# A change to a kernel

A Trainium2 kernel in raw Bass. Each change is traced through the code before it is run; then its result is given, and at the end why.

## The inputs

The reference program's inputs, by name, type and shape:

~~~text
x: float32 [128, 64, 128]
ctx_1024: float32 [128, 64, 128]
mask_BxS2_bf1: bool [128, 64]
g_xattn: float32 [2]
g_ffn: float32 [2]
L0_xattn_Wq: float32 [128, 128]
L0_xattn_bq: float32 [128]
L0_xattn_Wk: float32 [128, 128]
L0_xattn_bk: float32 [128]
L0_xattn_Wv: float32 [128, 128]
L0_xattn_bv: float32 [128]
L0_ffn_gate_w: float32 [32, 128]
L0_ffn_expert_gate: float32 [32, 64, 128]
L0_ffn_expert_up: float32 [32, 64, 128]
L0_ffn_expert_down: float32 [32, 128, 64]
L0_ffn_shared_gate_w: float32 [64, 128]
L0_ffn_shared_up_w: float32 [64, 128]
L0_ffn_shared_down_w: float32 [128, 64]
L1_xattn_Wq: float32 [1024, 128]
L1_xattn_Wkv: float32 [2048, 128]
L1_xattn_Wout: float32 [128, 1024]
L1_xattn_b_out: float32 [128]
L1_ffn_router_w: float32 [8, 128]
L1_ffn_w1: float32 [8, 512, 128]
L1_ffn_b1: float32 [8, 512]
L1_ffn_w2: float32 [8, 128, 512]
L1_ffn_b2: float32 [8, 128]
~~~

## The kernel

This version passes the check below. Parts that the changes do not touch are left out, as marked.

~~~python
from contextlib import ExitStack
import numpy as np
import concourse.bass as bass
from concourse import mybir
F32 = mybir.dt.float32
F32R = mybir.dt.float32r
BF16 = mybir.dt.bfloat16
U8 = mybir.dt.uint8
ALU = mybir.AluOpType
ACT = mybir.ActivationFunctionType
X = mybir.AxisListType.X
P = 128
B, S, D = 128, 64, 128
NT = B * S // P
EPS = 1e-5
def counted(value):
# ... lines 17 to 23 stand in the diff
    sq_in, sq_out = sem("ln_variance_ready"), sem("ln_root_ready")
    def on_vector(dve):
        with dve.Fori(0, NT // 8) as k:
            for u in range(8):
                dve.bn_stats(s.stats[:, bass.ds(k * 8 + u, 1), :], s.x[:, bass.ds(k * 8 + u, 1), :])
        dve.drain()
        mean_even, mean_odd = s.stats[:, :, 1], s.stats[:, :, 4]
        dve.tensor_tensor(s.mean[:, :], mean_even, mean_odd, ALU.add)
        dve.tensor_tensor(s.rstd[:, :], mean_even, mean_odd, ALU.subtract)
        dve.tensor_tensor(s.var[:, :], s.stats[:, :, 2], s.stats[:, :, 5], ALU.add)
        dve.drain()
        dve.tensor_scalar(s.mean[:, :], s.mean[:, :], 0.5, None, ALU.mult)
        dve.tensor_tensor(s.rstd[:, :], s.rstd[:, :], s.rstd[:, :], ALU.mult)
        dve.tensor_scalar(s.var[:, :], s.var[:, :], 1.0 / D, EPS, ALU.mult, ALU.add)
        dve.drain()
        dve.scalar_tensor_tensor(out=s.var[:, :], in0=s.rstd[:, :], scalar=0.25, in1=s.var[:, :],
                                 op0=ALU.mult, op1=ALU.add).then_inc(sq_in, 1)
        dve.wait_ge(sq_out, 1)
        dve.reciprocal(s.rstd[:, :], s.root[:, :])
        dve.drain()
    def on_scalar(act):
        act.wait_ge(sq_in, 1)
        act.activation(s.root[:, :], s.var[:, :], ACT.Sqrt, bias=0.0).then_inc(sq_out, 1)
    return on_vector, on_scalar
def split_on_pool(pool, source, chunks, width, hi, lo, staging, loaded, split):
    for k in range(chunks + 1):
        if k < chunks:
            if counted(k - 1):
                pool.wait_ge(split, k - 1)
            pool.dma_start(staging[:, k % 2, 0:width], source[:, k * width:(k + 1) * width]).then_inc(loaded[k % 2], 16)
        if k:
            c = slice((k - 1) * width, k * width)
            part = staging[:, (k - 1) % 2, 0:width]
            pool.wait_ge(loaded[(k - 1) % 2], 16 * ((k - 1) // 2 + 1))
            pool.tensor_copy(hi[:, c], part)
            pool.drain()
            pool.tensor_tensor(lo[:, c], part, hi[:, c].bitcast(F32), ALU.subtract).then_inc(split, 1)
def normalized(dve, s, z, k, n):
    for t in range(n):
        last = dve.tensor_scalar(z[:, t, :], s.x[:, bass.ds(k + t, 1), :], s.mean[:, bass.ds(k + t, 1)],
                                 s.rstd[:, bass.ds(k + t, 1)], ALU.subtract, ALU.mult)
    return last
def setup(nc, s, a):
    with ExitStack() as ctx:
        loaded = ctx.enter_context(nc.semaphore("loaded"))
        gates = ctx.enter_context(nc.semaphore("gates"))
        block = ctx.enter_context(nc.Block())
        pieces = [(s.x[:, 16 * k:16 * k + 16, :], a["x"][:, 16 * k:16 * k + 16, :]) for k in range(4)]
        pieces += [(s.ident[:, :], a["ident"]), (s.gates[:, 0:2], a["g_xattn"].partition_broadcast(P)),
                   (s.gates[:, 2:4], a["g_ffn"].partition_broadcast(P)), (s.tri[:, :, :], a["tri"])]
        @block.sync
        def _(sp):
            for dst, src in pieces:
                sp.dma_start(dst, src).then_inc(loaded, 16)
            sp.wait_ge(loaded, 16 * len(pieces))
        @block.scalar
        def _(act):
# ... lines 81 to 119 stand in the diff
        ln_vector, ln_scalar = layernorm_statistics(s, sem)
# ... lines 121 to 287 stand in the diff
    dve.tensor_tensor(tmp.larger[:, :, :, :], other, own, ALU.is_gt)
    dve.tensor_tensor(tmp.equal[:, :, :, :], other, own, ALU.is_equal)
    dve.drain()
    dve.tensor_tensor(tmp.equal[:, :, :, :], tmp.equal[:, :, :, :], s.tri[:, :, :].unsqueeze(1).broadcast_to([P, 4, 8, 8]), ALU.mult)
    dve.drain()
    dve.tensor_tensor(tmp.larger[:, :, :, :], tmp.larger[:, :, :, :], tmp.equal[:, :, :, :], ALU.add)
    dve.drain()
    dve.tensor_reduce(tmp.rank[:, :, :], tmp.larger[:, :, :, :], X, ALU.add)
    dve.drain()
    dve.tensor_scalar(tmp.sel[:, :, :], tmp.rank[:, :, :], float(k), None, ALU.is_lt)
    dve.drain()
def experts_0(nc, s, a):
    N, C = NT // 4, 17
    G, U, DN = 0, 2112, 4224
    with ExitStack() as ctx:
        def sb(name, shape, dt=F32):
            return ctx.enter_context(nc.sbuf_tensor("e0_" + name, shape, dt))
        def ps(name, shape, dt=F32):
            return ctx.enter_context(nc.psum_tensor("e0_" + name, shape, dt))
        def sem(name):
            return ctx.enter_context(nc.semaphore("e0_" + name))
# ... lines 309 to 312 left out
        zT = sb("zT", [P, 2, 512])
# ... lines 314 to 326 left out
        out_sum, turned = ps("out_sum", [P, 512]), ps("turned", [P, 512])
        turned_bf = turned[0:96, 0:256].bitcast(BF16)
        loaded, consts = sem("loaded"), sem("consts")
        gate_mm, up_mm, spread_mm, down_mm = sem("gate_mm"), sem("up_mm"), sem("spread_mm"), sem("down_mm")
        gated_ready, raised_ready, hidden_ready = sem("gated_ready"), sem("raised_ready"), sem("hidden_ready")
        yT_ready, y_mm, x_new = sem("yT_ready"), sem("y_mm"), sem("x_new")
        z_ready, zT_mm, zT_hi_ready, zT_ready = sem("z_ready"), sem("zT_mm"), sem("zT_hi_ready"), sem("zT_ready")
        logits_mm, scored_ready, parts_ready = sem("logits_mm"), sem("scored_ready"), sem("parts_ready")
        weights_mm, weights_ready = sem("weights_mm"), sem("weights_ready")
        ln_vector, ln_scalar = layernorm_statistics(s, sem)
        block = ctx.enter_context(nc.Block())
        def rows(j):
# ... lines 339 to 347 left out
        def _(sp):
            for dst, src in small:
                sp.dma_start(dst, src).then_inc(loaded, 16)
            sp.wait_ge(loaded, 16 * len(small))
        @block.tensor
        def _(pe):
            pe.wait_ge(loaded, 16 * len(small))
            pe.wait_ge(consts, 1)
            def turn_z(n):
                pe.wait_ge(z_ready, n + 1)
                if counted(n):
                    pe.wait_ge(weights_ready, n)
                for t in range(4):
                    last = pe.transpose(turned[:, t * P:(t + 1) * P], z[:, t, :], s.ident[:, :])
                last.then_inc(zT_mm, 1)
# ... lines 363 to 393 left out
            def body(i, has_previous, has_next):
# ... lines 395 to 437 left out
            def score(n):
                act.wait_ge(logits_mm, n + 1)
                act.activation(scored[:, :, :], turned[:, 0:P].rearrange("p (t e) -> p t e", t=4), ACT.Sigmoid,
                               bias=0.0).then_inc(scored_ready, 1)
# ... lines 442 to 511 left out
            def update(n):
                dve.wait_ge(y_mm, n + 1)
                xt = s.x[:, bass.ds(4 * n, 4), :]
                dve.scalar_tensor_tensor(out=xt, in0=turned[:, :].rearrange("p (t c) -> p t c", t=4),
                                         scalar=s.gates[:, 2:3], in1=xt, op0=ALU.mult, op1=ALU.add).then_inc(x_new, 1)
# ... lines 517 to 559 left out
def attention_1(nc, s, a):
    N = NT // 2
    SCALE = 64.0 ** -0.5
    with ExitStack() as ctx:
        def sb(name, shape, dt=F32):
            return ctx.enter_context(nc.sbuf_tensor("a1_" + name, shape, dt))
        def ps(name, shape, dt=F32):
            return ctx.enter_context(nc.psum_tensor("a1_" + name, shape, dt))
        def sem(name):
            return ctx.enter_context(nc.semaphore("a1_" + name))
# ... lines 570 to 577 left out
        ctxT, ctx_in = sb("ctxT", [P, 2 * P]), sb("ctx", [P, 2, D])
        c_hi, c_lo = sb("c_hi", [P, 2, 2, D], F32R), sb("c_lo", [P, 2, 2, D], F32R)
        g = sb("g", [P, 16, 2 * P])
        top, den, rden = sb("top", [P, 2, 16]), sb("den", [P, 2, 16]), sb("rden", [P, 2, 16])
        probs = sb("probs", [P, 2, 8 * P])
# ... lines 583 to 587 left out
        scores = ps("scores", [P, 2, 8, 2, S])
        work = ps("work", [P, 2, 512])
        out_sum = ps("out_sum", [P, 512])
        turned = ps("turned", [P, 512])
        loaded, prepared = sem("loaded"), sem("prepared")
        w_mm, w_ready = sem("w_mm"), sem("w_ready")
        ctxT_in, ctx_loaded, c_hi_ready, c_ready = sem("ctxT_in"), sem("ctx_loaded"), sem("c_hi_ready"), sem("c_ready")
        z_ready, zT_mm, zT_hi_ready, zT_ready = sem("z_ready"), sem("zT_mm"), sem("zT_hi_ready"), sem("zT_ready")
        g_mm, g_ready, mask_ready = sem("g_mm"), sem("g_ready"), sem("mask_ready")
        scores_mm, shifted, exped, den_ready, normed = (sem("scores_mm"), sem("shifted"), sem("exped"),
                                                        sem("den_ready"), sem("normed"))
        pT_mm, pT_hi_ready, pT_ready = sem("pT_mm"), sem("pT_hi_ready"), sem("pT_ready")
        u_mm, u_ready, out_mm, yT_ready, y_mm, x_new = (sem("u_mm"), sem("u_ready"), sem("out_mm"), sem("yT_ready"),
                                                        sem("y_mm"), sem("x_new"))
        w_loaded, w_split = [sem("w_loaded_even"), sem("w_loaded_odd")], sem("w_split")
        ln_vector, ln_scalar = layernorm_statistics(s, sem)
        with nc.Block() as block:
# ... lines 605 to 609 left out
            def _(sp):
                for dst, src in small:
                    sp.dma_start(dst, src).then_inc(loaded, 16)
                sp.wait_ge(loaded, 16 * len(small))
            @block.tensor
            def _(pe):
                pe.wait_ge(loaded, 16 * len(small))
                for k in range(8):
                    if counted(k - 1):
                        pe.wait_ge(w_ready, k - 1)
                    left, right = (heads_in, heads_in2) if k < 4 else (gh, gh2)
                    for q in range(4):
                        h = 4 * (k % 4) + q
                        last = pe.matmul(work[:, k % 2, q * D:(q + 1) * D], left[:, h, :], right[:, h, :], start=True, stop=True)
                    last.then_inc(w_mm, 1)
            @block.vector
            def _(dve):
# ... lines 627 to 629 left out
                for k in range(8):
                    c = slice(4 * (k % 4), 4 * (k % 4) + 4)
                    src = work[:, k % 2, :].rearrange("p (h d) -> p h d", d=D)
                    dve.wait_ge(w_mm, k + 1)
                    if k < 4:
                        dve.tensor_copy(m_hi[:, c, :], src)
                        dve.drain()
                        dve.tensor_tensor(m_lo[:, c, :], src, m_hi[:, c, :].bitcast(F32), ALU.subtract).then_inc(w_ready, 1)
                    else:
                        dve.tensor_copy(n_w[:, c, :], src).then_inc(w_ready, 1)
                ln_vector(dve)
            @block.scalar
            def _(act):
                ln_scalar(act)
        block = ctx.enter_context(nc.Block())
        @block.sync
        def _(sp):
            def load(k):
                if counted(2 * k):
                    sp.wait_ge(scores_mm, 2 * k)
                sp.dma_start(ctxT[:, :], a["ctxT"][:, bass.ds(k * (2 * P), 2 * P)]).then_inc(ctxT_in, 16)
                if counted(k):
                    sp.wait_ge(c_ready, k)
                sp.dma_start(ctx_in[:, :, :], a["ctx"][:, bass.ds(2 * k, 2), :]).then_inc(ctx_loaded, 16)
            load(0)
            with sp.Fori(1, N) as k:
                load(k)
        @block.gpsimd
        def _(pool):
            def body(i, has_previous, has_next):
                for t in range(2):
                    pool.wait_ge(den_ready, 2 * i + t + 1)
                    p = probs[:, t, :].rearrange("p (g j) -> p g j", j=S)
                    pool.tensor_tensor(p, p, rden[:, t, :].unsqueeze(2).broadcast_to([P, 16, S]), ALU.mult).then_inc(normed, 1)
            split_on_pool(pool, a["w_moe1"], 8, 1024, s.w_hi, s.w_lo, s.staging, w_loaded, w_split)
            steps(pool, N, body)
        @block.vector
        def _(dve):
            def mask(k):
                m = mask_row[:, bass.ds(k * 256, 256)].rearrange("p (t c) -> p t c", t=2)
                return dve.tensor_scalar(mask_add[:, :, :], m, -1.0, MASKED, ALU.add, ALU.mult).then_inc(mask_ready, 1)
            def low_part(k):
                dve.wait_ge(zT_hi_ready, k + 1)
                dve.tensor_tensor(zT_lo[:, :], turned[:, 0:2 * P], zT_hi[:, :].bitcast(F32), ALU.subtract).then_inc(zT_ready, 1)
            def context_low(k):
                dve.wait_ge(c_hi_ready, k + 1)
                for b in range(2):
                    rows = slice(64 * b, 64 * b + 64)
                    last = dve.tensor_tensor(c_lo[rows, :, b, :], ctx_in[rows, :, :], c_hi[rows, :, b, :].bitcast(F32), ALU.subtract)
                last.then_inc(c_ready, 1)
            def update(k):
                dve.wait_ge(y_mm, k + 1)
                xt = s.x[:, bass.ds(2 * k, 2), :]
                dve.scalar_tensor_tensor(out=xt, in0=turned[:, 0:2 * P].rearrange("p (t c) -> p t c", t=2),
                                         scalar=s.gates[:, 1:2], in1=xt, op0=ALU.mult, op1=ALU.add).then_inc(x_new, 1)
            mask(0)
            normalized(dve, s, z, 0, 2).then_inc(z_ready, 1)
            low_part(0)
            def body(i, has_previous, has_next):
                if has_next:
                    dve.wait_ge(zT_mm, i + 1)
                    normalized(dve, s, z, 2 * i + 2, 2).then_inc(z_ready, 1)
                for t in range(2):
# ... lines 693 to 699 stand in the diff
                            update(i - 1)
                    elif has_next:
                        mask(i + 1)
                        low_part(i + 1)
                context_low(i)
                for t in range(2):
                    dve.wait_ge(exped, 2 * i + t + 1)
                    dve.tensor_reduce(den[:, t, :], probs[:, t, :].rearrange("p (g j) -> p g j", j=S), X, ALU.add)
                    dve.drain()
                    dve.reciprocal(rden[:, t, :], den[:, t, :]).then_inc(den_ready, 1)
                for t in range(2):
                    for half in range(2):
                        c = slice(half * 512, half * 512 + 512)
                        dve.wait_ge(pT_hi_ready, 4 * i + 2 * t + half + 1)
                        dve.tensor_tensor(pT_lo[:, c], scores[:, t, 4 * half:4 * half + 4, :, :].rearrange("p r b j -> p (r b j)"),
                                          pT_hi[:, c].bitcast(F32), ALU.subtract).then_inc(pT_ready, 1)
                    for half in range(2):
                        for b in range(2):
# ... lines 718 to 721 left out
                            at = t * P + b * S
                            dve.tensor_copy(u[:, 8 * half:8 * half + 8, at:at + S],
                                            work[:, b, :].rearrange("p (h i) -> p h i", i=S)).then_inc(u_ready, 1)
# ... lines 725 to 727 left out
        def _(act):
            def high_part(k):
# ... lines 730 to 732 left out
                act.activation(zT_hi[:, :], turned[:, 0:2 * P], ACT.Copy, bias=0.0).then_inc(zT_hi_ready, 1)
            def keep_g(k, chunks):
                for c in chunks:
                    act.wait_ge(g_mm, 8 * k + c + 1)
                    act.activation(g[:, 2 * c:2 * c + 2, :], work[:, c % 2, :].rearrange("p (h i) -> p h i", h=2), ACT.Copy,
                                   bias=0.0).then_inc(g_ready, 1)
            def output_turned(k):
                act.wait_ge(out_mm, k + 1)
                act.activation(yT[:, :], out_sum[:, 0:2 * P], ACT.Identity, bias=b_out[:, 0:1]).then_inc(yT_ready, 1)
            def context_high(k):
# ... lines 743 to 745 left out
                for b in range(2):
                    rows = slice(64 * b, 64 * b + 64)
# ... lines 748 to 751 left out
            def body(i, has_previous, has_next):
# ... lines 753 to 757 left out
                for t in range(2):
                    act.wait_ge(shifted, 2 * i + t + 1)
                    act.activation(probs[:, t, :], probs[:, t, :], ACT.Exp, bias=0.0, scale=SCALE).then_inc(exped, 1)
                    if has_next:
                        keep_g(i + 1, range(4 * t, 4 * t + 4))
                for t in range(2):
                    for half in range(2):
# ... lines 765 to 767 left out
                        act.activation(pT_hi[:, half * 512:half * 512 + 512],
                                       scores[:, t, 4 * half:4 * half + 4, :, :].rearrange("p r b j -> p (r b j)"), ACT.Copy,
                                       bias=0.0).then_inc(pT_hi_ready, 1)
# ... lines 771 to 773 left out
        def _(pe):
            def turn_z(k):
                pe.wait_ge(z_ready, k + 1)
                for t in range(2):
                    last = pe.transpose(turned[:, t * P:(t + 1) * P], z[:, t, :], s.ident[:, :])
                last.then_inc(zT_mm, 1)
            def make_g(k):
                pe.wait_ge(zT_ready, k + 1)
                for c in range(8):
                    if counted(8 * k + c - 1):
                        pe.wait_ge(g_ready, 8 * k + c - 1)
                    for q in range(2):
                        h = 2 * c + q
                        dst = work[:, c % 2, q * 256:q * 256 + 256]
# ... lines 788 to 798 left out
            def body(i, has_previous, has_next):
# ... lines 800 to 802 left out
                for t in range(2):
                    if counted(4 * i - 2 + 2 * t):
                        pe.wait_ge(pT_ready, 4 * i - 2 + 2 * t)
                    for half in range(2):
# ... lines 807 to 809 left out
                        for h in range(8 * half, 8 * half + 8):
                            for b in range(2):
                                at = t * P + b * S
# ... lines 813 to 853 left out
def experts_1(nc, s, a):
    N, C = NT // 4, 32
    LAG = 3
    DOWN = 4096
    with ExitStack() as ctx:
        def sb(name, shape, dt=F32):
            return ctx.enter_context(nc.sbuf_tensor("e1_" + name, shape, dt))
        def ps(name, shape, dt=F32):
            return ctx.enter_context(nc.psum_tensor("e1_" + name, shape, dt))
        def sem(name):
            return ctx.enter_context(nc.semaphore("e1_" + name))
# ... lines 865 to 870 left out
        zT = sb("zT", [P, 2, 512])
# ... lines 872 to 878 left out
        logit, shifted = sb("logit", [P, 4, 8]), sb("shifted", [P, 4, 8])
        total, weights = sb("total", [P, 4]), sb("weights", [P, 2, 4, 8])
        up, sums = ps("up", [P, 4, 512]), ps("sums", [P, 2, 4, D])
        logits_ps, turned = ps("logits", [P, 512]), ps("turned", [P, 512])
        loaded, consts = sem("loaded"), sem("consts")
        up_mm, hidden_ready, down_mm = sem("up_mm"), sem("hidden_ready"), sem("down_mm")
        sums_mm, scaled_ready, added = sem("sums_mm"), sem("scaled_ready"), sem("added")
        x_new, stored = sem("x_new"), sem("stored")
        z_ready, zT_mm, zT_hi_ready, zT_ready = sem("z_ready"), sem("zT_mm"), sem("zT_hi_ready"), sem("zT_ready")
        logits_mm, logits_read, exp_in, exp_out = sem("logits_mm"), sem("logits_read"), sem("exp_in"), sem("exp_out")
        ln_vector, ln_scalar = layernorm_statistics(s, sem)
        block = ctx.enter_context(nc.Block())
# ... lines 891 to 894 left out
        def _(sp):
            for dst, src in small:
                sp.dma_start(dst, src).then_inc(loaded, 16)
            with sp.Fori(0, N) as n:
                sp.wait_ge(x_new, n + 1)
                sp.dma_start(s.out[:, bass.ds(4 * n, 4), :], s.x[:, bass.ds(4 * n, 4), :]).then_inc(stored, 16)
            sp.wait_ge(stored, 16 * N)
        @block.gpsimd
        def _(pool):
            def body(i, has_previous, has_next):
                for u in range(2):
                    n = 2 * i + u
                    for e in range(1, 8):
                        if counted(7 * n + e - 1):
                            pool.wait_ge(added, 7 * n + e - 1)
                        pool.wait_ge(scaled_ready, 8 * n + e + 1)
                        pool.tensor_tensor(acc[:, u, :, :], acc[:, u, :, :], scaled[:, e % 2, :, :], ALU.add).then_inc(added, 1)
            steps(pool, N // 2, body)
# ... lines 913 to 916 left out
            def turn_z(n):
                pe.wait_ge(z_ready, n + 1)
                if counted(n):
                    pe.wait_ge(zT_ready, n)
                for t in range(4):
                    last = pe.transpose(turned[:, t * P:(t + 1) * P], z[:, t, :], s.ident[:, :])
                last.then_inc(zT_mm, 1)
# ... lines 924 to 969 left out
        def _(act):
            ln_scalar(act)
            def high_part(n, u):
                act.wait_ge(zT_mm, n + 1)
                act.activation(zT_hi[:, u, :], turned[:, :], ACT.Copy, bias=0.0)
                act.activation(zT[:, u, :], turned[:, :], ACT.Copy, bias=0.0).then_inc(zT_hi_ready, 1)
            def exponential(n):
                act.wait_ge(exp_in, n + 1)
                act.activation(shifted[:, :, :], shifted[:, :, :], ACT.Exp, bias=0.0).then_inc(exp_out, 1)
            high_part(0, 0)
            exponential(0)
            def body(i, has_previous, has_next):
                for u in range(2):
                    n = 2 * i + u
                    prev, nxt = has_previous or u == 1, has_next or u == 0
                    for q in range(C):
                        act.wait_ge(up_mm, C * n + q + 1)
                        if counted(C * n + q - 3):
                            act.wait_ge(down_mm, C * n + q - 3)
                        act.activation(hidden[:, q % 4, :], up[:, q % 4, :], ACT.Gelu, bias=b1[:, q:q + 1]).then_inc(hidden_ready, 1)
                        if q == 8 and nxt:
                            high_part(n + 1, 1 - u)
                        if q == 24 and nxt:
                            exponential(n + 1)
            steps(act, N // 2, body)
        @block.vector
        def _(dve):
# ... lines 997 to 1015 left out
            def route(n):
# ... lines 1017 to 1021 left out
                dve.tensor_tensor(shifted[:, :, :], logit[:, :, :], total[:, :].unsqueeze(2).broadcast_to([P, 4, 8]),
                                  ALU.subtract).then_inc(exp_in, 1)
            def weigh(n, u):
                dve.wait_ge(exp_out, n + 1)
                dve.tensor_tensor(shifted[:, :, :], shifted[:, :, :], tmp.sel[:, :, :], ALU.mult)
                dve.drain()
                dve.tensor_reduce(total[:, :], shifted[:, :, :], X, ALU.add)
                dve.drain()
                dve.reciprocal(total[:, :], total[:, :])
                dve.drain()
                dve.tensor_tensor(weights[:, u, :, :], shifted[:, :, :], total[:, :].unsqueeze(2).broadcast_to([P, 4, 8]), ALU.mult)
                dve.drain()
            def scale(n, e, u):
                dve.wait_ge(down_mm, C * n + 4 * e + 4)
                dst = scaled[:, e % 2, :, :]
# ... lines 1037 to 1039 left out
                else:
                    dst = acc[:, u, :, :]
                dve.tensor_tensor(dst, sums[:, e % 2, :, :], weights[:, u, :, e].unsqueeze(2).broadcast_to([P, 4, D]),
                                  ALU.mult).then_inc(scaled_ready, 1)
            def update(n, u):
                dve.wait_ge(added, 7 * n + 7)
                xt = s.x[:, bass.ds(4 * n, 4), :]
                dve.scalar_tensor_tensor(out=xt, in0=acc[:, u, :, :], scalar=s.gates[:, 3:4], in1=xt, op0=ALU.mult,
                                         op1=ALU.add).then_inc(x_new, 1)
# ... lines 1049 to 1052 left out
            def body(i, has_previous, has_next):
# ... lines 1054 to 1074 left out
def build(nc, a, out):
    s = Shared()
    s.out = out
    with ExitStack() as ctx:
        def sb(name, shape, dt=F32):
            return ctx.enter_context(nc.sbuf_tensor(name, shape, dt))
        s.x = sb("x_sb", [P, NT, D])
        s.ident, s.gates, s.tri = sb("ident_sb", [P, P]), sb("gates_sb", [P, 4]), sb("tri_sb", [P, 8, 8])
        s.stats, s.mean, s.var = sb("ln_stats", [P, NT, 6]), sb("ln_mean", [P, NT]), sb("ln_var", [P, NT])
        s.root, s.rstd = sb("ln_root", [P, NT]), sb("ln_rstd", [P, NT])
        s.w_hi, s.w_lo = sb("w_hi", [P, 8192], F32R), sb("w_lo", [P, 8192], F32R)
        s.staging = sb("staging", [P, 2, 1280])
        setup(nc, s, a)
        for stage in STEPS:
            stage(nc, s, a)
class Shared:
    pass
STEPS = [attention_0, experts_0, attention_1, experts_1]
def laid_out(inputs):
    v = {k: np.asarray(x) for k, x in inputs.items()}
    c = np.ascontiguousarray
    E0, I0 = 32, 64
    E1, F1 = 8, 512
    tokens = lambda t: c(t.reshape(NT, P, D).transpose(1, 0, 2))
    wkv = v["L1_xattn_Wkv"]
    heads = lambda w: c(w.reshape(16, 64, D).transpose(1, 0, 2))
    down = v["L0_ffn_expert_down"].transpose(0, 2, 1).reshape(16, P, D).transpose(1, 0, 2).reshape(P, 16 * D)
    shared_down = np.zeros((P, D), np.float32)
    shared_down[0:I0] = v["L0_ffn_shared_down_w"].T
# ... lines 1104 to 1113 stand in the diff
    return {
# ... lines 1115 to 1122 stand in the diff
                                    down, shared_down], 1)),
        "wq1": heads(v["L1_xattn_Wq"]), "wk1": heads(wkv[:1024]), "wv1": heads(wkv[1024:]),
        "wo1": heads(v["L1_xattn_Wout"].T), "bo1": v["L1_xattn_b_out"].reshape(D, 1),
        "router1": c(v["L1_ffn_router_w"].T),
# ... lines 1127 to 1133 stand in the diff
def kernel(**inputs):
    import concourse.bacc as bacc
    from concourse.bass_utils import run_bass_kernel_spmd
    nc = bacc.Bacc("TRN2", target_bir_lowering=False, num_devices=1)
    arrays = {f"in_{name}": v for name, v in laid_out(inputs).items()}
    a = {name[3:]: nc.dram_tensor(name, v.shape, mybir.dt.from_np(v.dtype), kind="ExternalInput").ap()
         for name, v in arrays.items()}
    out = nc.dram_tensor("out", (P, NT, D), F32, kind="ExternalOutput").ap()
    build(nc, a, out)
    got = run_bass_kernel_spmd(nc, [arrays], core_ids=[0]).results[0]["out"]
    return np.ascontiguousarray(got.reshape(P, NT, D).transpose(1, 0, 2)).reshape(B, S, D)
~~~

## The check

Each version is built for the chip and then run in the instruction-level simulator with its race detector on. The run must end, and the outputs must be finite and agree with the reference within bounds. A version can fail by a data race, a semaphore race, a deadlock, NaN or inf, wrong values, a read of memory that it has not written, or a refusal by the build. The simulator fills memory that was never written with NaN and refuses most reads of bytes that still belong to an earlier tile. The race detector takes semaphore waits and drains, with what follows from them, as order. Queue order serves between TensorE's matmuls and transposes, except in the row-tile case below; on another engine it does not order a compute instruction's write after an earlier compute instruction's read, whatever the distance. It also counts as data races, when nothing orders them, two engines on one PSUM bank and 32-partition quadrant, reads included; two matmuls from different row tiles of one tiling mode into one bank and quadrant; and two Pool instructions in which different Q7 cores both read or both write the same 16 partitions, the cores being counted from each operand's start partition. A wait on an engine's compute instruction covers its earlier compute instructions. Most reads of SBUF or PSUM bytes last written under another tensor's name are refused, padding included.

## Change 1, to the kernel above

~~~diff
--- before.py
+++ after.py
@@ -17,7 +17,8 @@
     return not isinstance(value, int) or value > 0
 def steps(eng, n, body):
     body(0, False, True)
-    with eng.Fori(1, n - 1) as i:
+    body(1, True, True)
+    with eng.Fori(2, n - 1) as i:
         body(i, True, True)
     body(n - 1, True, False)
 def layernorm_statistics(s, sem):
@@ -81,39 +82,47 @@
             act.wait_ge(loaded, 16 * len(pieces))
             act.activation(s.gates[:, :], s.gates[:, :], ACT.Tanh, bias=0.0).then_inc(gates, 1)
             act.wait_ge(gates, 1)
+def score_tops(dve, top, scores):
+    dve.tensor_reduce(top, scores.rearrange("p (g j) -> p g j", j=S), X, ALU.max)
+    dve.drain()
+def less_tops(dve, out, scores, top):
+    return dve.tensor_tensor(out.rearrange("p (g j) -> p g j", j=S), scores.rearrange("p (g j) -> p g j", j=S),
+                             top.unsqueeze(2).broadcast_to([P, 16, S]), ALU.subtract)
 def softmax_shifted(dve, out, scores, top):
-    dve.tensor_reduce(top, scores, X, ALU.max)
-    dve.drain()
-    m = top.rearrange("p (g r) -> p g r", g=4).unsqueeze(3).broadcast_to([P, 4, 4, S])
-    return dve.tensor_tensor(out.rearrange("p (g r j) -> p g r j", g=4, r=4), scores, m, ALU.subtract)
+    score_tops(dve, top, scores)
+    return less_tops(dve, out, scores, top)
 def attention_0(nc, s, a):
     N = NT // 2
     SCALE = 8.0 ** -0.5
     with ExitStack() as ctx:
         def sb(name, shape, dt=F32):
-            return ctx.enter_context(nc.sbuf_tensor(name, shape, dt))
+            return ctx.enter_context(nc.sbuf_tensor("a0_" + name, shape, dt))
         def ps(name, shape, dt=F32):
-            return ctx.enter_context(nc.psum_tensor(name, shape, dt))
+            return ctx.enter_context(nc.psum_tensor("a0_" + name, shape, dt))
         def sem(name):
             return ctx.enter_context(nc.semaphore("a0_" + name))
         wq, wk, wv = sb("wq", [P, D]), sb("wk", [P, D]), sb("wv", [P, D])
         bq, bk, bv = sb("bq", [P, 1]), sb("bk", [P, 1]), sb("bv", [P, D])
         head_mask, bq_masked = sb("head_mask", [P, 4]), sb("bq_masked", [P, 4])
-        place = sb("place", [P, 2, P])
-        ctxT = sb("ctxT", [P, 2 * P])
+        par_mask, place = sb("par_mask", [P, 2]), sb("place", [P, 2, 2, D])
+        ctxT_k, ctxT_v = sb("ctxT_k", [P, 2 * P]), sb("ctxT_v", [P, 2 * P])
         z, zT = sb("z", [P, 2, D]), sb("zT", [P, 2 * P])
-        qm, kT = sb("qm", [P, 4, 4, S]), sb("kT", [P, 2 * P])
-        v1 = sb("v1", [P, 2, 8, 17])
-        top = sb("top", [P, 2, 16])
+        qm, kz = sb("qm", [P, 4, 4, S]), sb("kz", [P, 4, 4, S])
+        vz = sb("vz", [P, 2, 8, 2, 16])
+        top, den, rden = sb("top", [P, 2, 16]), sb("den", [P, 2, 16]), sb("rden", [P, 2, 16])
+        below_top = sb("below_top", [P, 2, 8 * P])
         probs, probsT = sb("probs", [P, 2, 8 * P]), sb("probsT", [P, 2, 8 * P])
-        rden, ob = sb("rden", [P, 2, 16]), sb("ob", [P, 2, 2, P])
-        scores = ps("scores", [P, 4, 2, 2, 2, S])
-        bank4, bank5 = ps("bank4", [P, 512]), ps("bank5", [P, 512])
-        heads = ps("heads", [P, 2, 512])
-        loaded, consts, ctx_in = sem("loaded"), sem("consts"), sem("ctx_in")
+        heads = sb("heads", [P, 2, 2, S])
+        scores = ps("scores", [P, 2, 2, 4, 2, S])
+        turned = ps("turned", [P, 2, 512])
+        late = ps("late", [P, 512])
+        early = ps("early", [P, 512])
+        loaded, consts = sem("loaded"), sem("consts")
+        k_in, v_in = sem("k_in"), sem("v_in")
         z_ready, zT_mm, zT_ready = sem("z_ready"), sem("zT_mm"), sem("zT_ready")
         qk_mm, qk_ready, v_mm, v_ready = sem("qk_mm"), sem("qk_ready"), sem("v_mm"), sem("v_ready")
         scores_mm, shifted, exped = sem("scores_mm"), sem("shifted"), sem("exped")
+        den_ready, normed = sem("den_ready"), sem("normed")
         pT_mm, pT_ready = sem("pT_mm"), sem("pT_ready")
         heads_mm, heads_ready, y_mm, x_new = sem("heads_mm"), sem("heads_ready"), sem("y_mm"), sem("x_new")
         w_loaded, w_split = [sem("w_loaded_even"), sem("w_loaded_odd")], sem("w_split")
@@ -121,167 +130,223 @@
         block = ctx.enter_context(nc.Block())
         small = [(wq[:, :], a["wq0T"]), (wk[:, :], a["wk0T"]), (wv[:, :], a["wv0T"]), (bq[:, :], a["bq0"]),
                  (bk[:, :], a["bk0"]), (bv[:, :], a["bv0"].partition_broadcast(P)),
-                 (head_mask[:, :], a["head_mask"]), (place[:, :, :], a["place"])]
+                 (head_mask[:, :], a["head_mask"]), (par_mask[:, :], a["par_mask"]), (place[:, :, :, :], a["place"])]
         @block.sync
         def _(sp):
             for dst, src in small:
                 sp.dma_start(dst, src).then_inc(loaded, 16)
-            sp.dma_start(ctxT[:, :], a["ctxT"][:, 0:2 * P]).then_inc(ctx_in, 16)
+            sp.dma_start(ctxT_k[:, :], a["ctxT"][:, 0:2 * P]).then_inc(k_in, 16)
+            sp.dma_start(ctxT_v[:, :], a["ctxT"][:, 0:2 * P]).then_inc(v_in, 16)
             with sp.Fori(1, N) as k:
+                sp.wait_ge(qk_mm, k)
+                sp.dma_start(ctxT_k[:, :], a["ctxT"][:, bass.ds(k * (2 * P), 2 * P)]).then_inc(k_in, 16)
                 sp.wait_ge(v_mm, k)
-                sp.dma_start(ctxT[:, :], a["ctxT"][:, bass.ds(k * (2 * P), 2 * P)]).then_inc(ctx_in, 16)
+                sp.dma_start(ctxT_v[:, :], a["ctxT"][:, bass.ds(k * (2 * P), 2 * P)]).then_inc(v_in, 16)
         @block.gpsimd
         def _(pool):
+            def body(i, has_previous, has_next):
+                for t in range(2):
+                    pool.wait_ge(den_ready, 2 * i + t + 1)
+                    p = probs[:, t, :].rearrange("p (g j) -> p g j", j=S)
+                    pool.tensor_tensor(p, p, rden[:, t, :].unsqueeze(2).broadcast_to([P, 16, S]), ALU.mult).then_inc(normed, 1)
             split_on_pool(pool, a["w_moe0"], 5, 1280, s.w_hi, s.w_lo, s.staging, w_loaded, w_split)
-            pool.wait_ge(w_split, 5)
+            steps(pool, N, body)
         @block.vector
         def _(dve):
+            dve.memset(kz[:, :, :, :], 0.0)
+            dve.memset(vz[:, :, :, :, :], 0.0)
+            ln_vector(dve)
             dve.wait_ge(loaded, 16 * len(small))
-            dve.memset(v1[:, :, :, :], 1.0)
-            dve.memset(ob[:, :, :, :], 0.0)
             dve.tensor_scalar(bq_masked[:, :], head_mask[:, :], bq[:, 0:1], None, ALU.mult).then_inc(consts, 1)
-            ln_vector(dve)
             def values(k):
                 dve.wait_ge(v_mm, k + 1)
-                for t in range(2):
-                    last = dve.tensor_tensor(v1[:, t, :, 0:16], bank4[:, t * P:(t + 1) * P].rearrange("p (a c) -> p a c", c=16),
-                                             bv[:, :].rearrange("p (a c) -> p a c", c=16), ALU.add)
+                for b in range(2):
+                    rows = slice(64 * b, 64 * b + 64)
+                    v = early[rows, 0:2 * P].rearrange("p (t a c) -> p t a c", t=2, c=16)
+                    bias = bv[rows, :].rearrange("p (a c) -> p a c", c=16).unsqueeze(1).broadcast_to([64, 2, 8, 16])
+                    last = dve.tensor_tensor(vz[rows, :, :, b, :], v, bias, ALU.add)
                 last.then_inc(v_ready, 1)
+            def softmax_top(i, t):
+                dve.wait_ge(scores_mm, 2 * i + t + 1)
+                score_tops(dve, top[:, t, :], scores[:, t, :, :, :, :].rearrange("p h g b j -> p (h g b j)"))
+            def softmax_shift(t):
+                less_tops(dve, below_top[:, t, :], scores[:, t, :, :, :, :].rearrange("p h g b j -> p (h g b j)"),
+                          top[:, t, :]).then_inc(shifted, 1)
+            def denominators(i, t):
+                dve.wait_ge(exped, 2 * i + t + 1)
+                dve.tensor_reduce(den[:, t, :], probs[:, t, :].rearrange("p (g j) -> p g j", j=S), X, ALU.add)
+                dve.drain()
+                dve.reciprocal(rden[:, t, :], den[:, t, :]).then_inc(den_ready, 1)
+            def keep_heads(i, t):
+                dve.wait_ge(heads_mm, 2 * i + t + 1)
+                if counted(2 * i + t - 1):
+                    dve.wait_ge(y_mm, 2 * i + t - 1)
+                o = late[:, 0:2 * P].rearrange("p (h r i) -> p h r i", h=2, r=2)
+                dve.tensor_scalar(heads[:, t, :, :], o[:, :, 0, :], par_mask[:, 0:1], None, ALU.mult)
+                dve.drain()
+                dve.scalar_tensor_tensor(out=heads[:, t, :, :], in0=o[:, :, 1, :], scalar=par_mask[:, 1:2],
+                                         in1=heads[:, t, :, :], op0=ALU.mult, op1=ALU.add).then_inc(heads_ready, 1)
+            def update(k):
+                dve.wait_ge(y_mm, 2 * k + 2)
+                xt = s.x[:, bass.ds(2 * k, 2), :]
+                dve.scalar_tensor_tensor(out=xt, in0=late[:, 2 * P:4 * P].rearrange("p (t c) -> p t c", t=2),
+                                         scalar=s.gates[:, 0:1], in1=xt, op0=ALU.mult, op1=ALU.add).then_inc(x_new, 1)
             normalized(dve, s, z, 0, 2).then_inc(z_ready, 1)
-            values(0)
             def body(i, has_previous, has_next):
                 if has_next:
                     dve.wait_ge(zT_mm, i + 1)
                     normalized(dve, s, z, 2 * i + 2, 2).then_inc(z_ready, 1)
-                for t in range(2):
-                    if counted(4 * i - 2 + 2 * t):
-                        dve.wait_ge(pT_mm, 4 * i - 2 + 2 * t)
-                    dve.wait_ge(scores_mm, i + 1)
-                    softmax_shifted(dve, probs[:, t, :], scores[:, :, t, :, :, :].rearrange("p g r b j -> p g (r b) j"),
-                                    top[:, t, :]).then_inc(shifted, 1)
-                dve.wait_ge(heads_mm, i + 1)
-                if counted(i):
-                    dve.wait_ge(y_mm, i)
-                for b in range(2):
-                    o = heads[:, b, 0:272].rearrange("p (a c) -> p a c", c=17)
-                    dve.reciprocal(rden[:, b, :], o[:, :, 16])
-                dve.drain()
-                for b in range(2):
-                    for h in range(2):
-                        rows = slice(64 * h, 64 * h + 64)
-                        o = heads[rows, b, 0:272].rearrange("p (a c) -> p a c", c=17)[:, :, 8 * h:8 * h + 8]
-                        dst = ob[rows, b, :, :].rearrange("p t (a h d) -> p (t a) h d", h=2, d=8)[:, :, h, :]
-                        last = dve.tensor_tensor(dst, o, rden[rows, b, :].unsqueeze(2).broadcast_to([64, 16, 8]), ALU.mult)
-                last.then_inc(heads_ready, 1)
-                if has_next:
-                    values(i + 1)
-                dve.wait_ge(y_mm, i + 1)
-                xt = s.x[:, bass.ds(2 * i, 2), :]
-                dve.scalar_tensor_tensor(out=xt, in0=bank5[:, 0:2 * P].rearrange("p (t c) -> p t c", t=2),
-                                         scalar=s.gates[:, 0:1], in1=xt, op0=ALU.mult, op1=ALU.add).then_inc(x_new, 1)
+                if has_previous:
+                    values(i - 1)
+                    denominators(i - 1, 1)
+                softmax_top(i, 0)
+                softmax_shift(0)
+                softmax_top(i, 1)
+                if has_previous:
+                    keep_heads(i - 1, 0)
+                softmax_shift(1)
+                if has_previous:
+                    keep_heads(i - 1, 1)
+                denominators(i, 0)
+                if has_previous:
+                    update(i - 1)
             steps(dve, N, body)
+            values(N - 1)
+            denominators(N - 1, 1)
+            keep_heads(N - 1, 0)
+            keep_heads(N - 1, 1)
+            update(N - 1)
         @block.scalar
         def _(act):
             ln_scalar(act)
             act.wait_ge(consts, 1)
             def normalized_transposed(k):
                 act.wait_ge(zT_mm, k + 1)
-                act.activation(zT[:, :], bank5[:, 0:2 * P], ACT.Copy, bias=0.0).then_inc(zT_ready, 1)
-            def queries_and_keys(k):
+                act.activation(zT[:, :], early[:, 0:2 * P], ACT.Copy, bias=0.0).then_inc(zT_ready, 1)
+            def keys(k):
                 act.wait_ge(qk_mm, k + 1)
+                for g in range(4):
+                    rows = slice(32 * g, 32 * g + 32)
+                    act.activation(kz[rows, :, g, :], early[rows, 2 * P:4 * P].rearrange("p (b j) -> p b j", b=4),
+                                   ACT.Identity, bias=bk[rows, 0:1])
+            def queries(k):
                 for r in range(4):
-                    act.activation(qm[:, :, r, :], bank4[:, 0:2 * P].rearrange("p (b i) -> p b i", b=4), ACT.Identity, bias=bq_masked[:, r:r + 1],
-                                   scale=head_mask[:, r:r + 1])
-                act.activation(kT[:, :], bank4[:, 2 * P:4 * P], ACT.Identity, bias=bk[:, 0:1]).then_inc(qk_ready, 1)
+                    last = act.activation(qm[:, :, r, :], early[:, 0:2 * P].rearrange("p (b i) -> p b i", b=4), ACT.Identity,
+                                          bias=bq_masked[:, r:r + 1], scale=head_mask[:, r:r + 1])
+                last.then_inc(qk_ready, 1)
+            def keep_turned(i, t):
+                for half in range(2):
+                    act.wait_ge(pT_mm, 4 * i + 2 * t + half + 1)
+                    act.activation(probsT[:, t, half * 512:half * 512 + 512], turned[:, half, :], ACT.Copy,
+                                   bias=0.0).then_inc(pT_ready, 1)
+            def exponential(i, t):
+                if counted(4 * i - 2 + 2 * t):
+                    act.wait_ge(pT_mm, 4 * i - 2 + 2 * t)
+                act.wait_ge(shifted, 2 * i + t + 1)
+                act.activation(probs[:, t, :], below_top[:, t, :], ACT.Exp, bias=0.0, scale=SCALE).then_inc(exped, 1)
             normalized_transposed(0)
-            queries_and_keys(0)
+            keys(0)
+            queries(0)
             def body(i, has_previous, has_next):
                 if has_next:
                     normalized_transposed(i + 1)
-                for t in range(2):
-                    act.wait_ge(shifted, 2 * i + t + 1)
-                    act.activation(probs[:, t, :], probs[:, t, :], ACT.Exp, bias=0.0, scale=SCALE).then_inc(exped, 1)
-                    if t == 0 and has_next:
-                        queries_and_keys(i + 1)
-                if counted(i):
-                    act.wait_ge(heads_mm, i)
-                for q in range(4):
-                    act.wait_ge(pT_mm, 4 * i + q + 1)
-                    src = (bank5, bank4)[q % 2]
-                    act.activation(probsT[:, q // 2, (q % 2) * 512:(q % 2) * 512 + 512], src[:, :], ACT.Copy,
-                                   bias=0.0).then_inc(pT_ready, 1)
+                if has_previous:
+                    keep_turned(i - 1, 0)
+                exponential(i, 0)
+                if has_next:
+                    keys(i + 1)
+                if has_previous:
+                    keep_turned(i - 1, 1)
+                if has_next:
+                    queries(i + 1)
+                exponential(i, 1)
             steps(act, N, body)
+            keep_turned(N - 1, 0)
+            keep_turned(N - 1, 1)
         @block.tensor
         def _(pe):
             pe.wait_ge(loaded, 16 * len(small))
-            def transposed(k):
+            def turn_z(k):
                 pe.wait_ge(z_ready, k + 1)
+                if counted(k - 1):
+                    pe.wait_ge(v_ready, k - 1)
                 for t in range(2):
-                    last = pe.transpose(bank5[:, t * P:(t + 1) * P], z[:, t, :], s.ident[:, :])
+                    last = pe.transpose(early[:, t * P:(t + 1) * P], z[:, t, :], s.ident[:, :])
                 last.then_inc(zT_mm, 1)
             def project_qk(k):
                 pe.wait_ge(zT_ready, k + 1)
-                pe.wait_ge(ctx_in, 16 * (k + 1))
-                pe.matmul(bank4[:, 0:2 * P], wq[:, :], zT[:, :], start=True, stop=True)
-                pe.matmul(bank4[:, 2 * P:4 * P], wk[:, :], ctxT[:, :], start=True, stop=True).then_inc(qk_mm, 1)
-            def project_v():
+                pe.wait_ge(k_in, 16 * (k + 1))
+                pe.matmul(early[:, 0:2 * P], wq[:, :], zT[:, :], start=True, stop=True)
+                pe.matmul(early[:, 2 * P:4 * P], wk[:, :], ctxT_k[:, :], start=True, stop=True).then_inc(qk_mm, 1)
+            def project_v(k):
+                pe.wait_ge(v_in, 16 * (k + 1))
                 for t in range(2):
-                    last = pe.matmul(bank4[:, t * P:(t + 1) * P], ctxT[:, t * P:(t + 1) * P], wv[:, :], start=True, stop=True)
+                    last = pe.matmul(early[:, t * P:(t + 1) * P], ctxT_v[:, t * P:(t + 1) * P], wv[:, :], start=True, stop=True)
                 last.then_inc(v_mm, 1)
-            transposed(0)
+            def score(i, t):
+                if counted(2 * i + t - 1):
+                    pe.wait_ge(shifted, 2 * i + t - 1)
+                for b in range(2):
+                    for half in range(2):
+                        q = qm[:, 2 * t + b, 2 * half:2 * half + 2, :].rearrange("p r i -> p (r i)")
+                        last = pe.matmul(scores[:, t, half, :, b, :], q, kz[:, 2 * t + b, :, :], start=True, stop=True)
+                last.then_inc(scores_mm, 1)
+            def turn(i, t):
+                pe.wait_ge(normed, 2 * i + t + 1)
+                if counted(4 * i + 2 * t):
+                    pe.wait_ge(pT_ready, 4 * i + 2 * t)
+                for half in range(2):
+                    for q in range(4):
+                        pr = 4 * half + q
+                        last = pe.transpose(turned[:, half, q * P:(q + 1) * P], probs[:, t, pr * P:(pr + 1) * P], s.ident[:, :])
+                    last.then_inc(pT_mm, 1)
+            def weigh_values(i, t):
+                if counted(2 * i + t):
+                    pe.wait_ge(heads_ready, 2 * i + t)
+                if t == 0:
+                    pe.wait_ge(v_ready, i + 1)
+                    if counted(i):
+                        pe.wait_ge(x_new, i)
+                for half in range(2):
+                    pe.wait_ge(pT_ready, 4 * i + 2 * t + half + 1)
+                    for q in range(4):
+                        pr = 4 * half + q
+                        last = pe.matmul(late[32 * q:32 * q + 32, half * P:half * P + P], vz[:, t, pr, :, :].rearrange("p b c -> p (b c)"),
+                                         probsT[:, t, pr * P:(pr + 1) * P], start=True, stop=True)
+                last.then_inc(heads_mm, 1)
+            def output(k, t):
+                pe.wait_ge(heads_ready, 2 * k + t + 1)
+                for b in range(2):
+                    for half in range(2):
+                        last = pe.matmul(late[64 * b:64 * b + 64, 2 * P + t * P:2 * P + (t + 1) * P], heads[:, t, half, :],
+                                         place[:, b, half, :], start=(half == 0), stop=(half == 1))
+                last.then_inc(y_mm, 1)
+            turn_z(0)
             project_qk(0)
-            pe.wait_ge(qk_ready, 1)
-            project_v()
             def body(i, has_previous, has_next):
                 pe.wait_ge(qk_ready, i + 1)
-                if counted(2 * i):
-                    pe.wait_ge(shifted, 2 * i)
-                for t in range(2):
-                    for rp in range(2):
-                        for b in range(2):
-                            at = t * P + b * S
-                            for g in range(4):
-                                rows = slice(32 * g, 32 * g + 32)
-                                last = pe.matmul(scores[:, g, t, rp, b, :], qm[rows, 2 * t + b, 2 * rp:2 * rp + 2, :],
-                                                 kT[rows, at:at + S], start=True, stop=True)
-                last.then_inc(scores_mm, 1)
-                if counted(i):
-                    pe.wait_ge(x_new, i)
+                if has_previous:
+                    project_v(i - 1)
+                score(i, 0)
+                score(i, 1)
                 if has_next:
-                    transposed(i + 1)
-                pe.wait_ge(v_ready, i + 1)
+                    turn_z(i + 1)
+                if has_previous:
+                    turn(i - 1, 0)
                 if has_next:
                     project_qk(i + 1)
-                for t in range(2):
-                    pe.wait_ge(exped, 2 * i + t + 1)
-                    for half in range(2):
-                        if t:
-                            pe.wait_ge(pT_ready, 4 * i + half + 1)
-                        elif has_next:
-                            pe.wait_ge((zT_ready, qk_ready)[half], i + 2)
-                        dst = (bank5, bank4)[half]
-                        for q in range(4):
-                            pr = 4 * half + q
-                            last = pe.transpose(dst[:, q * P:(q + 1) * P], probs[:, t, pr * P:(pr + 1) * P], s.ident[:, :])
-                        last.then_inc(pT_mm, 1)
-                if counted(i):
-                    pe.wait_ge(heads_ready, i)
-                for t in range(2):
-                    pe.wait_ge(pT_ready, 4 * i + 2 * t + 2)
-                    for pr in range(8):
-                        for b in range(2):
-                            rows = slice(64 * b, 64 * b + 64)
-                            c = 17 * (8 * t + pr)
-                            last = pe.matmul(heads[:, b, c:c + 17], probsT[rows, t, pr * P:(pr + 1) * P], v1[rows, t, pr, :],
-                                             start=True, stop=True)
-                last.then_inc(heads_mm, 1)
-                if has_next:
-                    project_v()
-                pe.wait_ge(heads_ready, i + 1)
-                for b in range(2):
-                    last = pe.matmul(bank5[:, 0:2 * P], place[:, b, :], ob[:, b, :, :], start=(b == 0), stop=(b == 1))
-                last.then_inc(y_mm, 1)
+                if has_previous:
+                    weigh_values(i - 1, 0)
+                    turn(i - 1, 1)
+                    output(i - 1, 0)
+                    weigh_values(i - 1, 1)
+                    output(i - 1, 1)
             steps(pe, N, body)
+            project_v(N - 1)
+            for t in range(2):
+                turn(N - 1, t)
+                weigh_values(N - 1, t)
+                output(N - 1, t)
 def chosen(dve, s, tmp, values, k):
     other = values.unsqueeze(2).broadcast_to([P, 4, 8, 8])
     own = values.unsqueeze(3).broadcast_to([P, 4, 8, 8])
@@ -693,7 +758,7 @@
                     if counted(4 * i - 2 + 2 * t):
                         dve.wait_ge(pT_mm, 4 * i - 2 + 2 * t)
                     dve.wait_ge(scores_mm, 2 * i + t + 1)
-                    softmax_shifted(dve, probs[:, t, :], scores[:, t, :, :, :].rearrange("p (g r) b j -> p g (r b) j", g=4),
+                    softmax_shifted(dve, probs[:, t, :], scores[:, t, :, :, :].rearrange("p r b j -> p (r b j)"),
                                     top[:, t, :]).then_inc(shifted, 1)
                     if t == 0:
                         if has_previous:
@@ -1104,10 +1169,16 @@
     pick = np.zeros((3, E0, 16, 2, I0), np.float32)
     for e in range(E0):
         pick[:, e, e // 2, e % 2, :] = 1
-    place = np.zeros((2, 64, 2, 2, 64), np.float32)
-    for b in range(2):
-        for h in range(2):
-            place[h, :, b, b, :] = np.eye(64)
+    place = np.zeros((4, 2, 2, 8, 2, 2, D), np.float32)
+    par_mask = np.zeros((4, 2, 2, 8, 2), np.float32)
+    for g in range(4):
+        for r in range(4):
+            for d in range(8):
+                for b in range(2):
+                    place[g, b, r % 2, d, b, r // 2, 32 * g + 8 * r + d] = 1
+    for par in range(2):
+        par_mask[:, :, par, :, par] = 1
+    v_order = np.arange(D).reshape(4, 2, 16).transpose(1, 0, 2).reshape(D)
     head_mask = np.zeros((4, 4, 8, 4), np.float32)
     for r in range(4):
         head_mask[:, r, :, r] = 1
@@ -1115,8 +1186,8 @@
         "x": tokens(v["x"]), "ctx": tokens(v["ctx_1024"]), "ctxT": c(v["ctx_1024"].reshape(B * S, D).T),
         "mask": c(v["mask_BxS2_bf1"]).view(np.uint8).reshape(1, B * S),
         "g_xattn": v["g_xattn"], "g_ffn": v["g_ffn"],
-        "wq0T": c(v["L0_xattn_Wq"].T), "wk0T": c(v["L0_xattn_Wk"].T), "wv0T": c(v["L0_xattn_Wv"].T),
-        "bq0": v["L0_xattn_bq"].reshape(D, 1), "bk0": v["L0_xattn_bk"].reshape(D, 1), "bv0": v["L0_xattn_bv"],
+        "wq0T": c(v["L0_xattn_Wq"].T), "wk0T": c(v["L0_xattn_Wk"].T), "wv0T": c(v["L0_xattn_Wv"].T[:, v_order]),
+        "bq0": v["L0_xattn_bq"].reshape(D, 1), "bk0": v["L0_xattn_bk"].reshape(D, 1), "bv0": c(v["L0_xattn_bv"][v_order]),
         "router0": c(v["L0_ffn_gate_w"].T),
         "w_moe0": c(np.concatenate([v["L0_ffn_expert_gate"].reshape(E0 * I0, D).T, v["L0_ffn_shared_gate_w"].T,
                                     v["L0_ffn_expert_up"].reshape(E0 * I0, D).T, v["L0_ffn_shared_up_w"].T,
@@ -1127,7 +1198,7 @@
         "w_moe1": c(np.concatenate([v["L1_ffn_w1"].reshape(E1 * F1, D).T,
                                     v["L1_ffn_w2"].transpose(0, 2, 1).reshape(32, P, D).transpose(1, 0, 2).reshape(P, 32 * D)], 1)),
         "b1": c(v["L1_ffn_b1"].reshape(32, P).T), "b2": c(v["L1_ffn_b2"].reshape(1, E1 * D)),
-        "ident": np.eye(P, dtype=np.float32), "head_mask": head_mask.reshape(P, 4), "place": place.reshape(P, 2, P),
+        "ident": np.eye(P, dtype=np.float32), "head_mask": head_mask.reshape(P, 4), "place": place.reshape(P, 2, 2, D), "par_mask": par_mask.reshape(P, 2),
         "tri": c(np.broadcast_to(np.tril(np.ones((8, 8), np.float32), -1), (P, 8, 8))),
         "pick": c(pick.reshape(96, 16, P)), "part_mask": np.eye(3, dtype=np.float32),
     }
~~~

### Trace

1. Hunks in order.
- `steps`: trip 1 is peeled, the loop runs from 2. All four stages use it.
- `softmax_shifted` is split into `score_tops` and `less_tops`, on a flat 1024-column operand.
- `attention_0` buffers: prefix `a0_`; new `ctxT_k`, `ctxT_v`, `kz`, `vz`, `den`, `below_top`, SBUF `heads`, `par_mask`; PSUM `scores`, `turned`, `late`, `early`; semaphores `k_in`, `v_in`, `den_ready`, `normed`.
- SP: two context loads per trip. Pool: normalises `probs`, loses `wait_ge(w_split, 5)`.
- Vector, Scalar and Tensor bodies become a pipeline with lag 1 and an epilogue.
- `attention_1`: the call passes `(r b j)`.
- Host: `place`, `par_mask`, `v_order`.

2. PSUM. `scores` is 2·2·4·2·64 = 2048 fp32, 4 banks, one per (t, half). `turned` takes 2, `late` 1, `early` 1: 8 banks. New SBUF is about 45 KiB beside about 110 KiB shared, far below the limit.

3. Peeling. N = 32. `counted` is true for any loop register, so can a wait go negative? `keep_heads(i - 1, 0)` waits `y_mm >= 2i-3`: -1 at i = 1, now an int and skipped; 1 at i = 2. `weigh_values(i-1, 0)` waits `x_new >= i-1`, 1 at i = 2. The smallest n is 8, so `Fori(2, 7)` still runs. Parts of the other bodies are left out.

4. Bank `early`, three engines. Tensor trip i: `qk_ready >= i+1` (last of `queries(i)`, covering `keys(i)`), then `project_v(i-1)` writes. `values(i-1)` reads after `v_mm >= i`. `turn_z(i+1)` waits `v_ready >= i`. Scalar copies after `zT_mm >= i+2`. `project_qk(i+1)` waits `zT_ready >= i+2`; `keys` waits `qk_mm >= i+2`. Trip 0: no values pending, `counted(0)` skips. Does the epilogue `project_v(31)` overrun `values(30)`, with no `turn_z` before it? `weigh_values(30, 0)` in trip 31 waits `v_ready >= 31` first. The accesses form one chain.

5. Context loads. Load k of `ctxT_k` waits `qk_mm >= k`, the reader of load k-1, which had waited `k_in >= 16k`: one DMA in flight per semaphore. `v_in` and `v_mm` match this. SP blocks on `v_mm >= k` (trip k start) before key load k+1, needed later in the same trip k. No cycle.

6. `kz`, `qm`, `vz`. Both memsets precede the drains in `ln_vector` and the `consts` increment that Scalar awaits, so every byte is written under its name. `keys(i+1)` overwrites after `qk_mm >= i+2`; that matmul follows `score(i, *)` on Tensor, whose matmuls complete in program order per the Trainium skill, "TensorE: Matmul & The Clock Gate". `values(k)` waits on `project_v(k)` in trip k+1, after `weigh_values(k-1, *)` in trip k.

7. Softmax chain.
- `score(i, t)` waits `shifted >= 2i+t-1`, the count after shift (i-1, t): i = 5, t = 1 gives 10 = 2·4+1+1. The other t uses other banks.
- `below_top[t]`: its reader `exponential(i-1, t)` is covered by `denominators(i-1, t)`, which waits `exped` and stands before `softmax_shift(t)` of trip i for both t.
- `top[t]`: a drain in `softmax_top(i, 1)` or `denominators(i, 0)` lies between the read and the next write.
- `probs[t]`: `exponential` waits `pT_mm >= 4i-2+2t` = 4(i-1)+2t+2, the end of `turn(i-1, t)`, which followed `normed` and `den_ready`. Through `exped` this also frees `rden[t]` and `den[t]`.
- Pool operands all start at partition 0, so each core keeps its partitions.

8. `turned` and `probsT`. `turn(i, t)` waits `pT_ready >= 4i+2t`, all earlier copies. Scalar reads half 0 while Tensor writes half 1, another bank. `probsT[t]` is rewritten after `pT_mm` of a turn that follows `weigh_values` of the earlier trip.

9. Bank `late` holds heads in columns 0:256 and outputs in 256:512. Can Tensor write while Vector reads? For k = 3:
- weigh(3,0) waits `heads_ready >= 6`, `x_new >= 3`; gives `heads_mm` 7.
- keep_heads(3,0) reads; `heads_ready` 7.
- output(3,0) and weigh(3,1) both wait 7; `heads_mm` 8 covers both.
- keep_heads(3,1) reads; 8. output(3,1) waits 8; `y_mm` 8.
- update(3) waits `y_mm >= 8`; `x_new` 4 releases weigh(4,0).
Strict alternation, in the epilogue too. SBUF `heads[t]` is freed by `y_mm >= 2i+t-1`.

10. Accumulation. In `output`, b = 0 opens and closes on quadrants 0-1, b = 1 on 2-3; `start` clears only bits of the quadrants written, per the Trainium skill, "PSUM — Partial Sum Buffer". Every other matmul is a single group. All contract over 128 rows, so no row tiles meet. `weigh_values` writes at partitions 0, 32, 64, 96, each a listed tile position.

11. Deadlock, Tensor trip i in order. `score` needs shifts of Vector trip i-1. `turn_z` needs the first two items of Vector trip i, which need `zT_mm >= i+1` and `v_mm >= i`, already given. `turn(i-1, 0)` needs `denominators(i-1, 0)` from trip i-1. `turn(i-1, 1)` needs `exped >= 2i`, last in Scalar trip i-1, waiting `pT_mm >= 4i-4` from Tensor trip i-1. `output(i-1, 0)` needs `keep_heads`, behind tops whose scores exist. `weigh_values(i-1, 1)` needs `keep_turned(i-1, 1)`, behind `exponential(i, 0)` (`pT_mm >= 4i-2`, `shifted >= 2i+1`) and `keys(i+1)`, all issued earlier. Epilogue counts reach `normed` 64, `pT_ready` 128, `y_mm` 64.

12. Removed `w_split` wait. Tensor's wait on `normed` covers Pool's earlier split instructions, so `w_hi` and `w_lo` are ordered before the later stages.

13. Values. Feature 32g+8r+d belongs to head (g, r). `qm` keeps r on every g; `kz[:, batch, g]` is zero outside rows of g. The product is head (g, 2·half+r') in rows (r', i), columns (half, g, b, j), so pr = 4·half+g. `v_order` puts original columns 32g+16·half+c at group 4·half+g, for the bias too. `vz` keeps batch b in rows 64b. The result has partitions (g, b, par, d) and columns (half, r', i); `par_mask` keeps par = r', multiplying finite values by 0. `place[g, b, r%2, d, b, r//2, 32g+8r+d]` returns each value to its feature in token rows 64b+i of tile 2k+t. In `attention_1` the 16 groups of 64 keep their order.

14. Weighing. No unordered access, count mismatch, cycle or index error follows from the printed lines. The riskiest new access is the sharing of `late` between Tensor and Vector, closed by `pe.wait_ge(heads_ready, 2 * i + t)` and `pe.wait_ge(x_new, i)`. What remains is a build refusal of the fp32 column-tiled outputs or the five-dimensional memset, which no printed line shows. The version should pass.

Verdict before the run: it passes the check (chance of passing: 79 in 100).

### Result

The version passed the check.

## Why change 1 passed

A near version failed with a data race:

~~~text
PsumBankConflict: PSUM bank conflict (core 0): DVE READ(a0_late) and the earlier PE WRITE(a0_late) both use PSUM bank 6, partitions 0-31, and nothing orders them: the earlier instruction is PE instruction #64 and engine DVE is only synchronized with PE instructions through #62.
Prior Instruction I-728 :  PE Matmult out=[dt.float32@a0_late_set+256:[[512, 64], [1, 128]]] in=[dt.float32@a0_place_set+128:[[512, 128], [1, 128]], dt.float32@a0_heads_set+64:[[256, 128], [1, 64]]] start_tensor_calc=False stop_tensor_calc=True tile_size=(128, 64) tile_position=(0, 0) 
[cut]
~~~

From that version to this one (the hunks that bear on the fault; 4 others are left out):

~~~diff
--- before.py
+++ after.py
@@ -332,6 +339,6 @@
                     weigh_values(i - 1, 0)
                     turn(i - 1, 1)
+                    output(i - 1, 0)
                     weigh_values(i - 1, 1)
-                    output(i - 1, 0)
                     output(i - 1, 1)
             steps(pe, N, body)
~~~

The tightest place is the PSUM bank `late`: `keep_heads` reads columns 0:256 on VectorE and `output` writes columns 256:512 on TensorE. The Trainium skill, "PSUM — Partial Sum Buffer", states that two engines on one bank and quadrant collide even at disjoint columns. The message applies that rule.

`keep_heads(k, 1)` waits for `heads_mm >= 2k+2` and `y_mm >= 2k`. The second count covers the Tensor instructions only through `output(k-1, 1)`. The cover for `output(k, 0)` comes from the Tensor order: `output(i - 1, 0)` stands before `weigh_values(i - 1, 1)`, so the `heads_mm` increment of the latter covers it.

The near version had these two lines swapped. Its prior instruction I-728 writes `a0_late_set+256` on 64 partitions from `a0_place_set+128` and `a0_heads_set+64` with `start_tensor_calc=False`: `output` with t = 0, b = 0, half = 1. Counting Tensor instructions gives 16 through trip 0, then 2+8+2+8+2+8+8+8 = 46 more, so #62 ends `weigh_values(0, 1)` and #64 is the second matmul of `output(0, 0)`. The message as cut does not name the reader; it is likely the `tensor_scalar` in `keep_heads(0, 1)`.

The other direction is held by `pe.wait_ge(heads_ready, ...)` in `weigh_values` and `output`, and by `pe.wait_ge(x_new, i)`. On a chip: not run.

The trace in hindsight. Step 9 decided it: "`heads_mm` 8 covers both" holds because `output(3, 0)` is issued before `weigh_values(3, 1)`, the order that the near version lacked. Step 14 picks the right bank but names only the Tensor waits on `heads_ready` and `x_new`; those guard writes after reads, and the near fault lay on the side closed by that order.

Steps 1, 3 and 12 rest partly on left-out lines: the use of `steps` in `experts_0`, the other loop bodies, and the readers of `w_hi` and `w_lo`.

The result settles the two doubts of step 14 for the build and the simulator: the fp32 column-tiled outputs and the five-dimensional memset are accepted.

To carry over. When a change packs two results into different columns of one PSUM bank, list for each VectorE or ScalarE read every matmul into that bank and quadrant, and check that waits or drains, with what follows from them, order each before or after the read, as when it precedes the compute instruction whose increment the reader awaits or follows, on the Tensor queue, a wait that covers the read. The order of two calls on the Tensor queue can be the only thing that provides this cover.
